# A change to a kernel

A Trainium2 kernel in raw Bass. Each change is traced through the code before it is run; then its result is given, and at the end why.

## The inputs

From the reference program:

~~~python
kernel_name = 'mk_gps_d2_gnn_r32_60f088'
~~~

The reference program's inputs, by name, type and shape:

~~~text
x: float32 [3125, 256]
src: int32 [50000]
dst: int32 [50000]
edge_type_6: int32 [50000]
edge_weight: float32 [50000]
L0_gnn_W: float32 [4, 256, 64]
L0_gnn_bias: float32 [4, 64]
L0_gnn_ln1_g: float32 [4, 64]
L0_gnn_ln1_b: float32 [4, 64]
L0_gnn_ln2_g: float32 [256]
L0_gnn_ln2_b: float32 [256]
L0_mix_Wqkv: float32 [256, 768]
L0_mix_Wout: float32 [256, 256]
L0_mix_gamma: float32 [256]
L0_ffn_Wr: float32 [256, 8]
L0_ffn_br: float32 [8]
L0_ffn_W1: float32 [8, 256, 256]
L0_ffn_b1: float32 [8, 256]
L0_ffn_g1: float32 [8, 256]
L0_ffn_be1: float32 [8, 256]
L0_ffn_m1: float32 [8, 256]
L0_ffn_v1: float32 [8, 256]
L0_ffn_W2: float32 [8, 256, 256]
L0_ffn_b2: float32 [8, 256]
L0_ffn_g2: float32 [8, 256]
L0_ffn_be2: float32 [8, 256]
L0_ffn_m2: float32 [8, 256]
L0_ffn_v2: float32 [8, 256]
L0_ffn_Wo: float32 [8, 256, 256]
L0_ffn_bo: float32 [8, 256]
L1_gnn_W: float32 [6, 256, 256]
L1_gnn_b: float32 [6, 256]
L1_gnn_in_proj_w: float32 [768, 256]
L1_gnn_in_proj_b: float32 [768]
L1_gnn_attn_out_w: float32 [256, 256]
L1_gnn_attn_out_b: float32 [256]
L1_gnn_proj_w: float32 [256, 256]
L1_gnn_proj_b: float32 [256]
L1_mix_ln1_w: float32 [256]
L1_mix_ln1_b: float32 [256]
L1_mix_Wx: float32 [256, 256]
L1_mix_bx: float32 [256]
L1_mix_Wq: float32 [32, 32]
L1_mix_Wk: float32 [32, 32]
L1_mix_Wv: float32 [32, 32]
L1_mix_Wo: float32 [256, 256]
L1_mix_bo: float32 [256]
L1_mix_ln2_w: float32 [256]
L1_mix_ln2_b: float32 [256]
L1_mix_W1: float32 [1024, 256]
L1_mix_b1: float32 [1024]
L1_mix_W2: float32 [256, 1024]
L1_mix_b2: float32 [256]
L1_ffn_router_w: float32 [32, 256]
L1_ffn_router_b: float32 [32]
L1_ffn_W1: float32 [32, 256, 64]
L1_ffn_b1: float32 [32, 64]
L1_ffn_W2: float32 [32, 64, 256]
L1_ffn_b2: float32 [32, 256]
~~~

## The kernel

This version passes the check below. Parts that the changes do not touch are left out, as marked.

~~~python
from contextlib import ExitStack
import numpy as np
import concourse.bass as bass
from concourse import mybir
F32 = mybir.dt.float32
I32 = mybir.dt.int32
U32 = mybir.dt.uint32
ALU = mybir.AluOpType
ACT = mybir.ActivationFunctionType
AX = mybir.AxisListType
NODES = 3125
D = 256
P = 125
TILES = NODES // P
# ... lines 15 to 18 left out
EDGES = 50000
ETILES = EDGES // P
EB = 8
EROWS = 100
EBLK = ETILES // EROWS
REL = 6
# ... lines 25 to 29 left out
EXP = 32
EH = 64
# ... lines 32 to 38 stand in the diff
LOOK = 4
TURNS = ETILES // EB
def gps_two_layers(nc, A, out):
    ctx = ExitStack()
    with ctx:
        def sb(name, shape, dt=F32):
            return ctx.enter_context(nc.sbuf_tensor(name, shape, dt))
        def sem(name):
            return ctx.enter_context(nc.semaphore(name))
        def dram(name, shape, dt=F32):
            return nc.dram_tensor(name, shape, dt, kind="Internal").ap()
        ps = [ctx.enter_context(nc.psum_tensor(f"bank{i}", [128, 512], F32)) for i in range(8)]
# ... lines 51 to 54 left out
        rows = sb("rows", [P, TILES * D])
        ident = sb("ident", [128, 128])
# ... lines 57 to 63 left out
        gather_col = (src0.bitcast(I32), src1.bitcast(I32))
        zeros = sb("zeros", [128, D + 1])
# ... lines 66 to 72 stand in the diff
        class Counted:
            def __init__(self, handle, base):
                self.sem, self.base = handle, base
        counts = {}
        def counted(name, total):
            if name not in counts:
                counts[name] = [sem(name), 0]
            handle, base = counts[name]
            counts[name][1] += total
            return Counted(handle, base)
        class Carver:
            def __init__(self):
                self.at = 0
# ... lines 86 to 92 left out
        def phase_end(e, n):
            e.drain().then_inc(phase_done, 1)
            e.wait_ge(phase_done, engines * n)
        job_done = sem("job_done")
        def job_end(e, n):
            e.drain().then_inc(job_done, 1)
            e.wait_ge(job_done, 3 * n)
        def weave(e, step, first, turns, pieces):
            with e.Fori(0, turns) as k:
                for u in range(EB):
                    step(e, first + k, u)
                    for piece in pieces.get(u, ()):
                        piece(k)
        paces = {n: sem(f"pace_{n}") for n in ("act", "pool", "dve", "pe")}
        def own(e, name):
            e.sem_inc(paces[name], 1)
        def tiles(e, body, n=2):
            turns = TILES // n
            with e.Fori(0, turns) as k:
                for u in range(n):
                    body(n * k + u, u, k)
            for u in range(TILES % n):
                body(n * turns + u, u, turns)
        def tiles_lagged(e, ahead, behind):
            ahead(0, 0, 0)
            with e.Fori(0, TILES // 2) as k:
                ahead(2 * k + 1, 1, k)
                behind(2 * k, 0, k)
                ahead(2 * k + 2, 0, k + 1)
                behind(2 * k + 1, 1, k)
            behind(TILES - 1, 0, TILES // 2)
        def col(ap, i, n=1):
            return ap[:, bass.ds(i, n)]
        def cm(v):
            return v.rearrange("(c p) n -> p c n", p=128)
        def as3(ap, b):
            return ap.rearrange("p (a b) -> p a b", b=b)
        def over(ap, n):
            return ap.unsqueeze(2).broadcast_to([ap.shape[0], ap.shape[1], n])
        def row_of(v, n, parts=128):
            return v.rearrange("(a n) -> a n", a=1).broadcast_to([parts, n])
# ... lines 134 to 144 left out
        class Norm:
            def __init__(s, src, dst, affine, nb=5, turned=True):
                s.src, s.dst, s.affine, s.nb, s.make_turned = src, dst, affine, nb, turned
                s.stats_ready = counted("ln_stats_ready", 1)
                s.rstd_ready = counted("ln_rstd_ready", 1)
                if turned:
                    s.stage_ready = counted("ln_stage_ready", TILES)
                    s.turned = counted("ln_turned", TILES + nb)
                    s.turned_out = counted("ln_turned_out", TILES + nb)
                c = Carver()
                c.at = NORM_AT
                s.st = c(P, TILES * 6)
                s.a, s.b, s.q, s.mean, s.var, s.rstd = [c(P, TILES) for _ in range(6)]
                s.stage = as3(c(P, nb * D), D)
                c.at += 4 * max(0, affine - 1)
                s.gcol, s.bcol = c(128, 2), c(128, 2)
# ... lines 161 to 174 left out
            def turn(s, e, t, u):
                e.wait_ge(s.stage_ready.sem, s.stage_ready.base + t + 1)
                e.wait_ge(s.turned_out.sem, s.turned_out.base + t + 1)
                e.transpose(ps[u][:, 0:P], s.stage[:, u, 0:128], ident[0:P, 0:P])
                e.transpose(ps[u][:, P:2 * P], s.stage[:, u, 128:256], ident[0:P, 0:P]).then_inc(s.turned.sem, 1)
# ... lines 180 to 203 left out
            def tensor(s, e):
                e.sem_inc(s.turned.sem, s.nb)
                tiles(e, lambda t, u, k: s.turn(e, t, u), s.nb)
# ... lines 207 to 213 left out
            def woven_tensor(s, e, step, first):
                e.sem_inc(s.turned.sem, s.nb)
                weave(e, step, first, TILES // s.nb, {2 * b + 1: [lambda k, b=b: s.turn(e, s.nb * k + b, b)] for b in range(s.nb)})
                s.turn(e, TILES - 1, 0)
            def woven_scalar(s, e, step, first):
                e.sem_inc(s.turned_out.sem, s.nb)
                weave(e, step, first, TILES // s.nb, {2 * b + 1: [lambda k, b=b: s.move(e, s.nb * k + b, b)] for b in range(s.nb)})
# ... lines 221 to 234 stand in the diff
                s.pick = as3(c(P, EB * P), P)
                s.sums = as3(c(P, EB * (D + 1)), D + 1)
                s.same = c(P, P)
                s.junk = c(P, P)
                s.count = c(P, 1)
                s.move = c(P, 1)
                s.gather_index = c(P, EB, I32)
                s.scatter_index = c(P, EB, I32)
                assert c.at <= JOBS_AT
# ... lines 244 to 248 left out
            def sync_turns(s, e, first, last):
                with e.Fori(first, last) as i:
                    for h in range(2):
                        e.wait_ge(s.picked.sem, s.picked.base + (i - 1) * EB + (h + 1) * (EB // 2))
                        s.sync_load(e, i, h)
            def pick_tile(s, e, i, u):
                n = i * EB + u
                if u % (EB // 2) == 0:
                    half = s.keys_loaded[u // (EB // 2)]
                    e.wait_ge(half.sem, half.base + 16 * (i + 1))
# ... lines 259 to 261 left out
                if s.la == 0:
                    e.tensor_scalar(s.pick[:, u, :], keys, col(key_col[0], n), col(weight_col, n),
                                    ALU.is_equal, ALU.mult)
                else:
                    e.tensor_scalar(s.pick[:, u, :], keys, col(key_col[1], n), None, ALU.is_equal)
                e.drain()
                e.wait_ge(s.retired.sem, s.retired.base + n + 1)
                e.tensor_tensor_reduce(out=s.junk, in0=s.same, in1=earlier[:, :], scale=1.0, scalar=0.0,
                                       op0=ALU.mult, op1=ALU.add, accum_out=s.count)
                e.tensor_copy(s.gather_index[:, u:u + 1], col(gather_col[s.la], n))
                e.drain()
                e.tensor_scalar(s.move, s.count, 1.0, col(spare_gap[s.la], n), ALU.min, ALU.mult)
                e.drain()
                e.tensor_tensor(s.scatter_index[:, u:u + 1], s.move, col(key_col[s.la], n), ALU.add)
                e.drain().then_inc(s.picked.sem, 1)
            def vector_start(s, e):
                e.sem_inc(s.retired.sem, 6)
                for u in range(LOOK):
                    s.pick_tile(e, 0, u)
            def vector_step(s, e, i, u):
                s.pick_tile(e, i + (u + LOOK) // EB, (u + LOOK) % EB)
            def vector_end(s, e):
# ... lines 284 to 290 stand in the diff
                                    zeros[:, 0:s.width].unsqueeze(1).broadcast_to([128, half // 128, s.width])
                                    ).then_inc(s.scattered[k].sem, 16)
            def gather(s, e, i, u):
                e.wait_ge(s.picked.sem, s.picked.base + i * EB + u + 1)
                own(e, "pool")
                e.indirect_dma_start(out=s.got[:, u, 0:D], out_offset=None, in_=s.table[:, :],
# ... lines 297 to 307 stand in the diff
                e.memset(s.got[:, :, D:D + 1], 1.0)
                e.drain()
                e.wait_ge(table_written, 16 * (s.la + 1))
                for u in range(LOOK):
                    s.gather(e, 0, u)
            def gpsimd_step(s, e, i, u):
                s.scatter(e, i, u)
                s.gather(e, i + (u + LOOK) // EB, (u + LOOK) % EB)
            def gpsimd_end(s, e):
                for u in range(EB):
# ... lines 318 to 325 stand in the diff
                n = i * EB + u
                e.wait_ge(s.picked.sem, s.picked.base + n + 1)
                e.wait_ge(s.gathered[u].sem, s.gathered[u].base + 16 * (i + 1))
                e.wait_ge(s.sums_out.sem, s.sums_out.base + n + 1)
                e.matmul(ps[4 + u % 2][0:P, 0:s.width], s.pick[:, u, :], s.got[:, u, 0:s.width],
                         start=True, stop=True).then_inc(s.merged.sem, 1)
            def scalar_start(s, e):
                e.sem_inc(s.sums_out.sem, 2)
            def scalar_step(s, e, i, u):
                n = i * EB + u
                e.wait_ge(s.merged.sem, s.merged.base + n + EB + 1)
                e.wait_ge(s.retired.sem, s.retired.base + n + 1)
                e.activation(s.sums[:, u, 0:s.width], ps[4 + u % 2][0:P, 0:s.width], ACT.Copy).then_inc(s.sums_out.sem, 1)
        class Project:
            def __init__(s, weights, at=0):
                s.staged = counted("prj_staged", TILES)
                s.turned = counted("prj_turned", TILES + 2)
                s.moved = counted("prj_moved", TILES + 2)
                s.product = counted("prj_product", TILES + 2)
                s.used = counted("prj_used", TILES + 2)
                s.w = weights
                c = Carver()
                c.at = at
                s.stage = as3(c(P, 2 * D), D)
                s.lt = c(128, 2 * 2 * P).rearrange("p (u c n) -> p u c n", u=2, c=2)
                s.end = c.at
# ... lines 352 to 361 left out
            def turn(s, e, t, u):
                e.wait_ge(s.staged.sem, s.staged.base + t + 1)
                e.wait_ge(s.moved.sem, s.moved.base + t + 1)
                e.transpose(ps[u][:, 0:P], s.stage[:, u, 0:128], ident[0:P, 0:P])
                e.transpose(ps[u][:, P:2 * P], s.stage[:, u, 128:256], ident[0:P, 0:P]).then_inc(s.turned.sem, 1)
            def multiply(s, e, t, u):
                e.wait_ge(s.moved.sem, s.moved.base + t + 3)
                e.wait_ge(s.used.sem, s.used.base + t + 1)
                for c in range(2):
                    mm = e.matmul(ps[2 + u][0:P, 0:D], s.lt[:, u, c, :], s.w[:, c, :],
                                  start=(c == 0), stop=(c == 1))
                mm.then_inc(s.product.sem, 1)
            def move(s, e, t, u):
# ... lines 375 to 384 stand in the diff
            def out(s, u):
                return ps[2 + u][0:P, 0:D]
            def woven_tensor(s, e, step, first):
                e.sem_inc(s.turned.sem, 2)
# ... lines 389 to 405 left out
        class Attend:
            def __init__(s, at, scale, wqkv, bias, w_out):
# ... lines 408 to 522 left out
            def woven_vector(s, e, step, first, maxed):
# ... lines 524 to 552 left out
                def spread(t, u, k):
# ... lines 554 to 605 left out
        c.at = JOBS_AT
# ... lines 607 to 613 left out
        prj0 = Project(att0.m, att0.end)
        c.at = prj0.end
# ... lines 616 to 638 stand in the diff
            y = rows[:, lo * D:hi * D]
            mean, rs = (over(z[:, lo * heads:hi * heads], w) for z in (g_mean, g_rs))
# ... lines 641 to 664 left out
        gsem = {x: sem(f"gate_{x}") for x in ("lt_ready", "logits", "shifted", "exp")}
# ... lines 666 to 670 left out
        RW = REL * (D + 1)
# ... lines 672 to 681 stand in the diff
        c.at = at
# ... lines 683 to 691 left out
        scores = c(P, REL * REL * HEADS)
# ... lines 693 to 701 stand in the diff
        w_qkv1 = as3(c(128, 2 * 768), 768)
# ... lines 703 to 708 left out
        c.at = prj3.end
# ... lines 710 to 713 left out
        mlp_hidden_at = c.at
# ... lines 715 to 721 stand in the diff
        w_ao = as3(c(128, 2 * D), D)
        w_pr = as3(c(128, 2 * D), D)
        prj1.w, prj2.w = w_ao, w_pr
# ... lines 725 to 729 left out
        c.at = mlp_weights_at
# ... lines 731 to 734 left out
        assert c.at <= att1.m_at
        c.at = mlp_hidden_at
# ... lines 737 to 743 stand in the diff
        b_1 = c(128, 16)
# ... lines 745 to 763 stand in the diff
        ohT = rows[0:EXP, 0:NODES]
# ... lines 765 to 768 left out
        PRJ3_AT = ATT1_AT + TILES // 2
        LN4_AT = PRJ3_AT + TILES // 4
# ... lines 771 to 777 stand in the diff
        @block.sync
        def _(sp):
            sp.dma_start(as3(x_cur[:, :], D), A["x"].rearrange("(t p) d -> p t d", p=P)).then_inc(x_loaded, 16)
            for r, n in enumerate(("src", "dst", "edge_type_6")):
                sp.dma_start(as3(raw_i[r], P), A[n].rearrange("(a q j) -> q a j", q=EROWS, j=P)).then_inc(edge_loaded, 16)
            sp.dma_start(as3(raw_w, P), A["edge_weight"].rearrange("(a q j) -> q a j", q=EROWS, j=P)).then_inc(edge_loaded, 16)
            sp.wait_ge(edge_ready, 1)
            for la, k in enumerate((src_f, key1_f)):
                sp.dma_start(key_row[la].rearrange("(a q j) -> q a j", q=EROWS, j=P), as3(k, P)).then_inc(rows_written, 16)
            sp.wait_ge(rows_written, 32)
            phase_end(sp, 1)
# ... lines 789 to 795 stand in the diff
                msg[0].sync_load(sp, 0, h)
# ... lines 797 to 813 stand in the diff
            sp.dma_start(w_r[:, :, :], cm(A["L0_ffn_Wr"])).then_inc(ffn0_loaded, 16)
# ... lines 815 to 820 stand in the diff
                    sp.wait_ge(we_used, 2 * k + u + 1)
# ... lines 822 to 825 left out
            sp.dma_start(ln[3].gcol, A["mix1_ln1_w"]).then_inc(mix1_loaded, 16)
            sp.dma_start(ln[3].bcol, A["mix1_ln1_b"]).then_inc(mix1_loaded, 16)
            sp.dma_start(ln[4].gcol, A["mix1_ln2_w"]).then_inc(mix1_loaded, 16)
# ... lines 829 to 847 left out
            sp.dma_start(w_m1[:, :, :], cm(A["mix1_W1_T"])).then_inc(mlp_loaded, 16)
# ... lines 849 to 865 stand in the diff
            tiles(sp, load_rel)
            phase_end(sp, 12)
            sp.dma_start(w_ao[:, :, :], cm(A["gnn1_ao_T"])).then_inc(prj_loaded, 16)
            sp.dma_start(w_pr[:, :, :], cm(A["gnn1_pr_T"])).then_inc(prj_loaded, 16)
# ... lines 870 to 883 stand in the diff
            sp.dma_start(out.rearrange("(t p) d -> p t d", p=P), as3(x_cur[:, :], D)).then_inc(out_written, 16)
            sp.wait_ge(out_written, 16)
        @block.gpsimd
        def _(pool):
# ... lines 888 to 907 left out
            weave(pool, msg[0].gpsimd_step, NORM0_AT, TURNS - 1 - NORM0_AT, {})
# ... lines 909 to 922 stand in the diff
            pool.drain().then_inc(gparts, 1)
# ... lines 924 to 952 left out
            pool.sem_inc(asem["agg_free"], 1)
            def rel_sum(t, u, k):
                pool.wait_ge(rel_agg_loaded, 32 * (t + 1))
                pool.wait_ge(asem["turned"], t + 1)
                pool.tensor_tensor(agsum[:, :, :], ag1[:, 0, :, 0:D], ag1[:, 1, :, 0:D], ALU.add)
                pool.tensor_tensor(counts7[:, 0:REL].unsqueeze(2), ag1[:, 0, :, D:D + 1], ag1[:, 1, :, D:D + 1], ALU.add)
                pool.drain().then_inc(asem["summed"], 1)
                pool.sem_inc(asem["agg_free"], 1)
            def rel_prod(t, u, k):
                pool.wait_ge(asem["qkv_out"], REL * (t + 3))
                for i, r in enumerate(POOL_RELS):
                    pool.wait_ge(asem["pool_prod_used"], len(POOL_RELS) * t + i + 1)
                    pool.tensor_tensor(as3(pprod[:, i % 2, :], D), QK[:, u, r:r + 1, 0:D].broadcast_to([P, REL, D]),
                                       QK[:, u, :, D:2 * D], ALU.mult).then_inc(asem["pool_prod"], 1)
# ... lines 967 to 972 left out
            ln[5].gpsimd(pool)
# ... lines 974 to 979 stand in the diff
        @block.scalar
        def _(act):
# ... lines 982 to 996 left out
                act.wait_ge(gsem["logits"], t + 1)
                own(act, "act")
                act.activation(ltg[:, u, :, :], xnT[:, :, bass.ds(t * P, P)], ACT.Copy).then_inc(gsem["lt_ready"], 1)
# ... lines 1000 to 1004 left out
            with act.Fori(0, MOE // 2) as k:
                for u in range(2):
                    with act.Fori(0, CHUNKS) as c_:
                        ex = 2 * k + u
                        g = ex * CHUNKS + c_
                        for layer in range(2):
                            dst = (h1, h2)[layer]
                            for j in range(4):
                                h, oc = j // 2, j % 2
# ... lines 1014 to 1035 left out
            def gelu(c_, j):
                h, oc = j // 8, j % 8
                off, n = HALVES[h]
                act.wait_ge(m1_mm, c_ * 16 + j + 1)
                act.activation(m_h[:, oc, off:off + n], ps[j % 4][:, 0:n], ACT.Gelu,
                               bias=b_m1[:, oc:oc + 1]).then_inc(m1_out, 1)
            with act.Fori(0, CHUNKS) as c_:
                for at, units, _ in MLP_PLAN:
# ... lines 1044 to 1059 stand in the diff
            phase_end(act, 11)
            act.sem_inc(asem["qkv_out"], 2 * REL)
            def rel_move(t, u, k):
                act.wait_ge(asem["turned"], t + 2)
                for b in range(3):
                    act.activation(aT[:, 4 * b:4 * b + 4, :], as3(ps[b][:, 0:4 * P], P), ACT.Copy).then_inc(asem["moved"], 1)
# ... lines 1066 to 1068 left out
                act.drain().then_inc(asem["moved"], 1)
# ... lines 1070 to 1097 left out
            def ro_fill(t, u, k):
# ... lines 1099 to 1111 stand in the diff
                for j in range(32):
# ... lines 1113 to 1119 left out
        def _(pe):
# ... lines 1121 to 1131 left out
            job_end(pe, 1)
# ... lines 1133 to 1139 stand in the diff
            pe.wait_ge(bn_ready, 1)
            pe.sem_inc(gsem["logits"], 2)
            def logits(t, u, k):
                pe.wait_ge(gsem["lt_ready"], t + 1)
# ... lines 1144 to 1146 left out
                mm.then_inc(gsem["logits"], 1)
# ... lines 1148 to 1150 left out
            with pe.Fori(0, MOE // 2) as k:
                for u in range(2):
                    pe.wait_ge(we_loaded[u], 48 * (k + 1))
                    own(pe, "pe")
                    with pe.Fori(0, CHUNKS) as c_:
                        g = (2 * k + u) * CHUNKS + c_
                        for layer in range(2):
                            for j in range(4):
                                h, oc = j // 2, j % 2
# ... lines 1160 to 1200 left out
            def hidden(c_, j):
                h, oc = j // 8, j % 8
# ... lines 1203 to 1208 left out
            def output(c_, i):
# ... lines 1210 to 1214 left out
                mm.then_inc(m2_mm, 1)
            with pe.Fori(0, CHUNKS) as c_:
                for at, units, y in MLP_PLAN:
                    step(pe, MLP_AT + MLP_TURNS * c_ + at // EB, at % EB)
                    for j in units:
# ... lines 1220 to 1237 stand in the diff
                                   start=(oc == 0), stop=(oc == 1))
            mm.then_inc(asem["fold"], 1)
            phase_end(pe, 11)
            pe.sem_inc(asem["turned"], 1)
            def rel_turn(t, u, k):
                pe.wait_ge(asem["summed"], t + 1)
# ... lines 1244 to 1248 left out
                pe.transpose(ps[7][0:REL + 1, 0:P], counts7, ident[0:P, 0:P]).then_inc(asem["turned"], 1)
            def rel_qkv(t, u, k):
                for r in range(REL):
                    pe.wait_ge(asem["moved"], 4 * t + 4)
# ... lines 1253 to 1268 left out
            ln[5].tensor(pe)
# ... lines 1270 to 1288 stand in the diff
                    h, pc = j // 16, j % 16
# ... lines 1290 to 1305 left out
        def _(v):
# ... lines 1307 to 1349 left out
            add_mix0(TILES - 1)
# ... lines 1351 to 1357 stand in the diff
                v.tensor_tensor(col(rows, t * D, D), prjg.out(u), gnn_rows[:, 0, :], ALU.add)
                v.drain().then_inc(prjg.used.sem, 1)
# ... lines 1360 to 1384 left out
            for i in (0, 1):
                b_, g_, be_, m_, _ = (bnp[:, 5 * i + q, :] for q in range(5))
# ... lines 1387 to 1393 left out
            v.wait_ge(gsem["logits"], TILES + 2)
# ... lines 1395 to 1461 left out
            def add_mlp(c_, i):
# ... lines 1463 to 1465 left out
                v.drain().then_inc(m2_out, 1)
# ... lines 1467 to 1470 left out
            with v.Fori(0, CHUNKS) as c_:
                for n, (at, _, _) in enumerate(MLP_PLAN):
# ... lines 1473 to 1478 stand in the diff
            v.tensor_copy(row_mask, ident[0:REL + 1, 0:REL])
# ... lines 1480 to 1543 left out
            v.wait_ge(ffn1_loaded, 96)
# ... lines 1545 to 1567 stand in the diff
                v.drain()
# ... lines 1569 to 1584 left out
def kernel(**inputs):
# ... lines 1586 to 1590 left out
    def cols(v):
# ... lines 1592 to 1627 left out
~~~

## The check

Each version is built for the chip and then run in the instruction-level simulator with its race detector on. The run must end, and the outputs must be finite and agree with the reference within bounds. A version can fail by a data race, a semaphore race, a deadlock, NaN or inf, wrong values, a read of memory that it has not written, or a refusal by the build. The simulator fills memory that was never written with NaN and refuses most reads of bytes that still belong to an earlier tile.

## Change 1, to the kernel above

~~~diff
--- before.py
+++ after.py
@@ -32,7 +32,7 @@
 HID = 1024
 EPS = 1e-5
 BN_EPS = 1e-3
-TABLES = 2
+TABLES = (4, 2)
 AGG_ROWS = (3328, 18944)
 WIDTH = (D, D + 1)
 SEGS = (NODES, REL * NODES)
@@ -66,7 +66,7 @@
         ARENA = 24300
         arena = sb("arena", [128, ARENA])
         xn_table = dram("xn_table", [NODES, D])
-        agg = [[dram(f"agg{la}_{k}", [AGG_ROWS[la], WIDTH[la]]) for k in range(TABLES)] for la in range(2)]
+        agg = [[dram(f"agg{la}_{k}", [AGG_ROWS[la], WIDTH[la]]) for k in range(TABLES[la])] for la in range(2)]
         key_row = [dram(f"key_row{la}", [EDGES]) for la in range(2)]
         JOBS_AT = 6400
         NORM_AT = ARENA - 1600
@@ -221,14 +221,14 @@
                 s.move(e, TILES - 1, 0)
         class Messages:
             def __init__(s, la, table):
-                s.la, s.table, s.width = la, table, WIDTH[la]
+                s.la, s.table, s.width, s.tables = la, table, WIDTH[la], TABLES[la]
                 s.keys_loaded = [counted(f"msg_keys_loaded{h}", 16 * TURNS) for h in range(2)]
                 s.picked = counted("msg_picked", ETILES)
                 s.merged = counted("msg_merged", ETILES + EB)
                 s.sums_out = counted("msg_sums_out", ETILES + 2)
                 s.retired = counted("msg_retired", ETILES + 6)
                 s.gathered = [counted(f"msg_gathered{u}", 16 * TURNS) for u in range(EB)]
-                s.scattered = [counted(f"msg_scattered{k}", 32 + 16 * (ETILES // TABLES)) for k in range(TABLES)]
+                s.scattered = [counted(f"msg_scattered{k}", 32 + 16 * (ETILES // s.tables)) for k in range(s.tables)]
                 c = Carver()
                 s.keys = c(128, EB * P)
                 s.got = as3(c(P, EB * (D + 1)), D + 1)
@@ -284,7 +284,7 @@
                 for u in range(EB - LOOK):
                     s.vector_step(e, TURNS - 1, u)
             def clear(s, e):
-                for k in range(TABLES):
+                for k in range(s.tables):
                     half = AGG_ROWS[s.la] // 2
                     for h in range(2):
                         e.dma_start(agg[s.la][k][h * half:(h + 1) * half, :].rearrange("(p a) d -> p a d", p=128),
@@ -297,11 +297,11 @@
                                      in_offset=bass.IndirectOffsetOnAxis(ap=s.gather_index[:, u:u + 1], axis=0)
                                      ).then_inc(s.gathered[u].sem, 16)
             def scatter(s, e, i, u):
-                table = s.scattered[u % TABLES]
+                table = s.scattered[u % s.tables]
                 e.wait_ge(s.sums_out.sem, s.sums_out.base + i * EB + u + 3)
-                e.wait_ge(table.sem, table.base + 32 + 16 * (i * (EB // TABLES) + u // TABLES))
+                e.wait_ge(table.sem, table.base + 32 + 16 * (i * (EB // s.tables) + u // s.tables))
                 e.sem_inc(s.retired.sem, 1)
-                e.indirect_dma_start(out=agg[s.la][u % TABLES][:, :], in_=s.sums[:, u, 0:s.width], in_offset=None,
+                e.indirect_dma_start(out=agg[s.la][u % s.tables][:, :], in_=s.sums[:, u, 0:s.width], in_offset=None,
                                      out_offset=bass.IndirectOffsetOnAxis(ap=s.scatter_index[:, u:u + 1], axis=0),
                                      compute_op=ALU.add).then_inc(table.sem, 16)
             def gpsimd_start(s, e):
@@ -318,8 +318,8 @@
                     s.scatter(e, TURNS - 1, u)
                     if u < EB - LOOK:
                         s.gather(e, TURNS - 1, u + LOOK)
-                for k in range(TABLES):
-                    e.wait_ge(s.scattered[k].sem, s.scattered[k].base + 32 + 16 * (ETILES // TABLES))
+                for k in range(s.tables):
+                    e.wait_ge(s.scattered[k].sem, s.scattered[k].base + 32 + 16 * (ETILES // s.tables))
             def tensor_start(s, e):
                 e.sem_inc(s.merged.sem, EB)
             def tensor_step(s, e, i, u):
@@ -375,10 +375,10 @@
                 e.wait_ge(s.turned.sem, s.turned.base + t + 3)
                 e.wait_ge(s.product.sem, s.product.base + t + 1)
                 e.activation(s.lt[:, u, :, :], as3(ps[u][:, 0:2 * P], P), ACT.Copy).then_inc(s.moved.sem, 1)
-            def tensor(s, e):
+            def tensor(s, e, turn=None):
                 e.sem_inc(s.turned.sem, 2)
                 e.sem_inc(s.product.sem, 2)
-                tiles_lagged(e, lambda t, u, k: s.turn(e, t, u), lambda t, u, k: s.multiply(e, t, u))
+                tiles_lagged(e, turn or (lambda t, u, k: s.turn(e, t, u)), lambda t, u, k: s.multiply(e, t, u))
             def scalar(s, e):
                 e.sem_inc(s.moved.sem, 2)
                 tiles(e, lambda t, u, k: s.move(e, t, u))
@@ -616,23 +616,26 @@
         m0_st = c(P, TILES * 6)
         m0_a, m0_b, m0_q, m0_mean, m0_var, m0_rstd = [c(P, TILES) for _ in range(6)]
         m0_stats, m0_root = sem("mix0_stats"), sem("mix0_root")
+        mix0_end = c.at
         assert c.at <= NORM_AT
         msg = [Messages(0, xn_table), Messages(1, xn_table)]
         prjg = Project(None, 0)
         c = Carver()
-        c.at = prjg.end
+        c.at = mix0_end
         w_gnn0 = as3(c(128, 2 * D), D)
         prjg.w = w_gnn0
         gnn_rows = as3(c(P, 5 * D), D)
-        ag0 = c(P, 4 * D).rearrange("p (u k d) -> p u k d", u=2, k=2)
+        assert c.at <= NORM_AT
+        c.at = prjg.end
+        ag0 = c(P, 2 * TABLES[0] * D).rearrange("p (u k d) -> p u k d", u=2, k=TABLES[0])
         NG = TILES * HEADS
         g_st = c(P, NG * 6)
         g_a, g_b, g_q, g_mean, g_var, g_rs = [c(P, NG) for _ in range(6)]
         g_half = c(P, NG)
+        assert c.at <= mix0_end
         DVE_TILES = 17
         gnn0_loaded = sem("gnn0_loaded")
         agg0_loaded = [sem(f"agg0_loaded{u}") for u in range(2)]
-        agg0_free = sem("agg0_free")
         gvar, grstd, gparts = sem("gnn0_var"), sem("gnn0_rstd"), sem("gnn0_parts")
         def gnn0_norm(e, which, lo, hi, heads):
             w = D // heads
@@ -672,10 +675,13 @@
         QW = 3 * D
         c = Carver()
         xnT_flat = xnT[:, :, :].rearrange("p c n -> p (c n)")
+        c.at = ARENA - 2 * 2 * QW
         w_rq = [as3(xnT_flat[:, r * 2 * QW:(r + 1) * 2 * QW] if r < 4 else c(128, 2 * QW), QW) for r in range(REL)]
+        c.at = 0
         b_all = edge_cols[0:REL + 1, 0:QW]
         row_mask = c(REL + 1, REL)
         at = c.at
+        c.at = JOBS_AT
         w_relT = as3(c(128, 2 * RD), RD)
         w_in = as3(c(128, 2 * QW), QW)
         b_relT = as3(c(128, 2 * REL), REL)
@@ -693,9 +699,10 @@
         sc24 = c(P, REL * HEADS)
         pbar = c(P, REL * HEADS)
         vsum = c(P, D)
+        assert c.at <= ARENA - 2 * 2 * QW
         POOL_RELS = (2, 3, 4, 5)
         rel_agg_loaded = sem("rel_agg_loaded")
-        asem = {x: sem(f"relatt_{x}") for x in ("w", "fold", "fold_out", "consts", "agg_free", "summed", "turned", "moved",
+        asem = {x: sem(f"relatt_{x}") for x in ("w", "b", "fold", "fold_out", "consts", "agg_free", "summed", "turned", "moved",
                                                 "qkv", "qkv_out", "attended", "pool_prod", "pool_prod_used", "shifted", "exp")}
         c = Carver()
         c.at = JOBS_AT
@@ -715,7 +722,7 @@
         attended1 = sem("attended1")
         mix1_loaded, blk_cleared, blk_loaded, fold_mm, fold_out, bias_mm = (sem(f"mix1_{n}") for n in (
             "loaded", "blk_cleared", "blk_loaded", "fold_mm", "fold_out", "bias_mm"))
-        prj1 = Project(None, 0)
+        prj1 = Project(None, NORM_AT - 5000)
         prj2 = Project(None, prj1.end)
         c = Carver()
         c.at = prj2.end
@@ -737,7 +744,7 @@
         m_h = as3(c(128, 8 * CHUNK), CHUNK)
         m_o = p3_tmp
         assert c.at <= NORM_AT
-        mlp_loaded, m1_mm, m1_out, m2_mm, m2_out = (sem(f"mlp_{n}") for n in ("loaded", "m1_mm", "m1_out", "m2_mm", "m2_out"))
+        mlp_loaded, mlp_ended, m1_mm, m1_out, m2_mm, m2_out = (sem(f"mlp_{n}") for n in ("loaded", "ended", "m1_mm", "m1_out", "m2_mm", "m2_out"))
         c = Carver()
         w_1 = as3(c(128, 2 * EXP * EH), EXP * EH)
         w_2 = as3(c(128, 16 * D), D)
@@ -745,19 +752,22 @@
         w_ro = as3(c(128, 2 * EXP), EXP)
         b_ro = c(P, EXP)
         b_2 = c(EXP, D)
+        assert c.at <= NORM_AT - 5000
         e_col = c(128, 16)
         e_col_i = c(128, 16, I32)
         iota32 = c(P, EXP)
         iota32_i = c(P, EXP, I32)
+        ro_l, ro_c = [c(P, TILES * EXP) for _ in range(2)]
+        ro_m, ro_f = [c(P, TILES) for _ in range(2)]
+        e_number, e_number_i = c(EXP, 1), c(EXP, 1, I32)
+        ones_ro = c(P, 128)
         lt_ro = c(128, 4 * P).rearrange("p (u c n) -> p u c n", u=2, c=2)
-        ro_l = as3(c(P, 2 * EXP), EXP)
-        ro_m = as3(c(P, 2 * 8), 8)
-        ro_i = as3(c(P, 2 * 8, U32), 8)
-        ro_f = c(P, 2)
-        ro_h = as3(c(P, 2 * EXP), EXP)
         e_h = as3(c(128, 16 * CHUNK), CHUNK)
         ffn1_loaded = sem("ffn1_loaded")
-        rsem = {x: sem(f"route_{x}") for x in ("consts", "cols", "lt_ready", "logits", "ready", "turned", "copied")}
+        rsem = {x: sem(f"route_{x}") for x in ("consts", "lt_ready", "logits", "diagonal", "spread", "copied", "numbers")}
+        RO_BANK = 16
+        ro_diag = rows[:, NODES:2 * NODES]
+        RO_PIECES = [(at, min(512, NODES - at)) for at in range(0, NODES, 512)]
         x_mm, x_relu, x_masked, x_y, x_yout = (sem(f"moe1_{n}") for n in ("unit", "relu", "masked", "y", "y_out"))
         e_hot = c(EXP, CHUNK)
         idxT = xn_whole[:, 0:NODES]
@@ -771,7 +781,8 @@
         MLP_AT = LN4_AT + TILES // 4
         MLP_TURNS = 3
         MLP_END = MLP_AT + MLP_TURNS * CHUNKS
-        assert MLP_END < TURNS
+        FOLD_AT = MLP_END + 1
+        assert FOLD_AT + 2 < TURNS
         MLP_OUTPUT = {9: 0, 12: 1, 17: 2, 19: 3, 21: 4}
         MLP_PLAN = [(n, (n,) if n < 16 else (), MLP_OUTPUT.get(n)) for n in range(MLP_TURNS * EB)]
         block = ctx.enter_context(nc.Block())
@@ -789,7 +800,11 @@
             sp.dma_start(w_qkv0[:, :, :], cm(A["L0_mix_Wqkv"])).then_inc(mix0_loaded, 16)
             sp.dma_start(w_out0[:, :, :], cm(A["L0_mix_Wout"])).then_inc(mix0_loaded, 16)
             sp.dma_start(gamma0, row_of(A["L0_mix_gamma"], D, P)).then_inc(mix0_loaded, 16)
+            sp.dma_start(w_gnn0[:, :, :], cm(A["gnn0_W"])).then_inc(gnn0_loaded, 16)
+            for i, n in enumerate(("L0_gnn_bias", "L0_gnn_ln1_g", "L0_gnn_ln1_b", "L0_gnn_ln2_g", "L0_gnn_ln2_b")):
+                sp.dma_start(gnn_rows[:, i, :], row_of(A[n], D, P)).then_inc(gnn0_loaded, 16)
             sp.wait_ge(mix0_loaded, 48)
+            sp.wait_ge(gnn0_loaded, 96)
             phase_end(sp, 2)
             sp.dma_start(xn_table.rearrange("(t p) d -> p t d", p=P), as3(xn[:, :], D)).then_inc(table_written, 16)
             for h in range(2):
@@ -797,17 +812,12 @@
             msg[0].sync_turns(sp, 1, TURNS)
             sp.wait_ge(table_written, 16)
             phase_end(sp, 3)
-            sp.dma_start(w_gnn0[:, :, :], cm(A["gnn0_W"])).then_inc(gnn0_loaded, 16)
-            for i, n in enumerate(("L0_gnn_bias", "L0_gnn_ln1_g", "L0_gnn_ln1_b", "L0_gnn_ln2_g", "L0_gnn_ln2_b")):
-                sp.dma_start(gnn_rows[:, i, :], row_of(A[n], D, P)).then_inc(gnn0_loaded, 16)
             def load_agg(t, u, k):
-                sp.wait_ge(agg0_free, t + 1)
-                for tb in range(TABLES):
+                sp.wait_ge(prjg.turned.sem, prjg.turned.base + t + 1)
+                for tb in range(TABLES[0]):
                     sp.dma_start(ag0[:, u, tb, :], agg[0][tb][bass.ds(t * P, P), :]).then_inc(agg0_loaded[u], 16)
             tiles(sp, load_agg)
-            sp.wait_ge(gnn0_loaded, 96)
             phase_end(sp, 4)
-            phase_end(sp, 5)
             for i, n in enumerate(("L0_ffn_b1", "L0_ffn_g1", "L0_ffn_be1", "L0_ffn_m1", "L0_ffn_v1",
                                    "L0_ffn_b2", "L0_ffn_g2", "L0_ffn_be2", "L0_ffn_m2", "L0_ffn_v2")):
                 sp.dma_start(bnp[:, i, :], A[n]).then_inc(ffn0_loaded, 16)
@@ -815,6 +825,7 @@
             sp.dma_start(br_row, row_of(A["L0_ffn_br"], MOE, P)).then_inc(ffn0_loaded, 16)
             sp.dma_start(bo_rows.rearrange("p e d -> p (e d)"), row_of(A["L0_ffn_bo"], MOE * D, P)).then_inc(ffn0_loaded, 16)
             sp.wait_ge(ffn0_loaded, 13 * 16)
+            phase_end(sp, 5)
             phase_end(sp, 6)
             with sp.Fori(0, MOE // 2) as k:
                 for u in range(2):
@@ -849,17 +860,19 @@
             sp.dma_start(w_m2[:, :, :], A["mix1_W2_T"].rearrange("(c p) n -> p c n", p=128)).then_inc(mlp_loaded, 16)
             sp.dma_start(b_m1, A["mix1_b1"]).then_inc(mlp_loaded, 16)
             sp.dma_start(b_m2, row_of(A["L1_mix_b2"], D, P)).then_inc(mlp_loaded, 16)
-            msg[1].sync_turns(sp, PRJ3_AT + 1, TURNS)
-            phase_end(sp, 10)
+            msg[1].sync_turns(sp, PRJ3_AT + 1, MLP_END + 1)
+            sp.wait_ge(mlp_ended, 1)
             sp.dma_start(w_relT[:, :, :], cm(A["gnn1_W_T"])).then_inc(asem["w"], 16)
             sp.dma_start(w_in[:, :, :], cm(A["gnn1_in_T"])).then_inc(asem["w"], 16)
             sp.dma_start(b_relT[:, :, :], cm(A["gnn1_b_T"])).then_inc(asem["w"], 16)
-            sp.dma_start(b_all[REL:REL + 1, :], row_of(A["L1_gnn_in_proj_b"], QW, 1)).then_inc(asem["w"], 16)
-            sp.wait_ge(asem["w"], 64)
+            msg[1].sync_turns(sp, MLP_END + 1, TURNS)
+            phase_end(sp, 10)
+            sp.dma_start(b_all[REL:REL + 1, :], row_of(A["L1_gnn_in_proj_b"], QW, 1)).then_inc(asem["b"], 16)
+            sp.wait_ge(asem["b"], 16)
             phase_end(sp, 11)
             def load_rel(t, u, k):
                 sp.wait_ge(asem["agg_free"], t + 1)
-                for tb in range(TABLES):
+                for tb in range(TABLES[1]):
                     sp.dma_start(ag1[:, tb, :, :], agg[1][tb][0:REL * NODES, :]
                                  .rearrange("(r n) d -> n r d", r=REL)[bass.ds(t * P, P), :, :]
                                  ).then_inc(rel_agg_loaded, 16)
@@ -870,14 +883,14 @@
             sp.dma_start(b_ao, row_of(A["L1_gnn_attn_out_b"], D, P)).then_inc(prj_loaded, 16)
             sp.dma_start(b_pr, row_of(A["L1_gnn_proj_b"], D, P)).then_inc(prj_loaded, 16)
             sp.wait_ge(prj_loaded, 64)
-            phase_end(sp, 13)
-            phase_end(sp, 14)
-            phase_end(sp, 15)
             for d_, n in ((w_1, cm(A["ffn1_W1"])), (w_2, A["ffn1_W2"].rearrange("(c p) n -> p c n", p=128)), (w_ro, cm(A["ffn1_router_T"]))):
                 sp.dma_start(d_[:, :, :], n).then_inc(ffn1_loaded, 16)
             sp.dma_start(b_1, A["ffn1_b1"]).then_inc(ffn1_loaded, 16)
             sp.dma_start(b_ro, row_of(A["L1_ffn_router_b"], EXP, P)).then_inc(ffn1_loaded, 16)
             sp.dma_start(b_2, A["L1_ffn_b2"]).then_inc(ffn1_loaded, 16)
+            phase_end(sp, 13)
+            phase_end(sp, 14)
+            phase_end(sp, 15)
             sp.wait_ge(ffn1_loaded, 96)
             phase_end(sp, 16)
             phase_end(sp, 17)
@@ -909,14 +922,6 @@
             msg[0].gpsimd_end(pool)
             phase_end(pool, 3)
             pool.memset(g_half, -0.5)
-            pool.sem_inc(agg0_free, 2)
-            def add_tables(t, u, k):
-                pool.wait_ge(agg0_loaded[u], 32 * (k + 1))
-                pool.wait_ge(prjg.turned.sem, prjg.turned.base + t + 1)
-                pool.tensor_tensor(prjg.stage[:, u, :], ag0[:, u, 0, :], ag0[:, u, 1, :], ALU.add).then_inc(prjg.staged.sem, 1)
-                pool.wait_ge(prjg.staged.sem, prjg.staged.base + t + 1)
-                pool.sem_inc(agg0_free, 1)
-            tiles(pool, add_tables)
             pool.wait_ge(gvar, 1)
             pool.tensor_tensor(g_rs, g_var, g_half, ALU.pow).then_inc(grstd, 1)
             gnn0_norm(pool, 1, DVE_TILES, TILES, HEADS)
@@ -974,6 +979,8 @@
             phase_end(pool, 15)
             pool.iota(e_col_i, [[2, 16]], base=0, channel_multiplier=0)
             pool.iota(iota32_i, [[1, EXP]], base=0, channel_multiplier=0)
+            pool.iota(e_number_i, [[0, 1]], base=0, channel_multiplier=1)
+            pool.memset(ones_ro, 1.0)
             pool.drain().then_inc(rsem["consts"], 1)
             phase_end(pool, 16)
             phase_end(pool, 17)
@@ -1044,16 +1051,20 @@
                     step(act, MLP_AT + MLP_TURNS * c_ + at // EB, at % EB)
                     for j in units:
                         gelu(c_, j)
-            weave(act, step, MLP_END, TURNS - MLP_END, {})
+            job_end(act, 6)
+            weave(act, step, MLP_END, 1, {})
+            act.sem_inc(asem["fold_out"], 2)
+            for i in range(2 * REL):
+                step(act, FOLD_AT + i // EB, i % EB)
+                r, ic = i // 2, i % 2
+                act.wait_ge(asem["fold"], i + 1)
+                act.activation(w_rq[r][:, ic, 0:512], ps[2 * (i % 2)][:, :], ACT.Copy)
+                act.activation(w_rq[r][:, ic, 512:QW], ps[2 * (i % 2) + 1][:, 0:D], ACT.Copy).then_inc(asem["fold_out"], 1)
+            for u in range(2 * REL % EB, EB):
+                step(act, FOLD_AT + 1, u)
+            weave(act, step, FOLD_AT + 2, TURNS - FOLD_AT - 2, {})
             act.preload_act_table(ACT.Exp)
             phase_end(act, 10)
-            act.sem_inc(asem["fold_out"], 2)
-            for r in range(REL):
-                for ic in range(2):
-                    i = 2 * r + ic
-                    act.wait_ge(asem["fold"], i + 1)
-                    act.activation(w_rq[r][:, ic, 0:512], ps[2 * (i % 2)][:, :], ACT.Copy)
-                    act.activation(w_rq[r][:, ic, 512:QW], ps[2 * (i % 2) + 1][:, 0:D], ACT.Copy).then_inc(asem["fold_out"], 1)
             act.wait_ge(asem["fold"], 2 * REL + 1)
             act.activation(b_all[0:REL, 0:512], ps[4][0:REL, :], ACT.Copy)
             act.activation(b_all[0:REL, 512:QW], ps[5][0:REL, 0:D], ACT.Copy)
@@ -1099,13 +1110,11 @@
                 act.wait_ge(rsem["logits"], t + 1)
                 own(act, "act")
                 act.activation(lt_ro[:, u, :, :], xnT[:, :, bass.ds(t * P, P)], ACT.Copy).then_inc(rsem["lt_ready"], 1)
-            def ro_copy(t, u, k):
-                act.wait_ge(rsem["turned"], t + 1)
-                own(act, "act")
-                act.activation(ohT[:, bass.ds(t * P, P)], ps[2 + u][0:EXP, 0:P], ACT.Copy)
-                act.activation(idxT[:, bass.ds(t * P, P)], ps[4 + u][:, 0:P], ACT.Copy).then_inc(rsem["copied"], 1)
-            act.sem_inc(rsem["copied"], 2)
-            tiles_lagged(act, ro_fill, ro_copy)
+            tiles(act, ro_fill)
+            for i, (at, n) in enumerate(RO_PIECES):
+                act.wait_ge(rsem["spread"], i + 1)
+                act.activation(idxT[:, at:at + n], ps[i][:, 0:n], ACT.Copy)
+            act.drain().then_inc(rsem["numbers"], 1)
             phase_end(act, 16)
             act.sem_inc(x_relu, 4)
             with act.Fori(0, CHUNKS) as c_:
@@ -1133,7 +1142,15 @@
             prj0.woven_tensor(pe, msg[0].tensor_step, PRJ0_AT)
             weave(pe, msg[0].tensor_step, NORM0_AT, TURNS - NORM0_AT, {})
             phase_end(pe, 3)
-            prjg.tensor(pe)
+            def turn_tables(t, u, k):
+                pe.wait_ge(agg0_loaded[u], 16 * TABLES[0] * (k + 1))
+                pe.wait_ge(prjg.moved.sem, prjg.moved.base + t + 1)
+                for c_ in range(2):
+                    for tb in range(TABLES[0]):
+                        mm = pe.matmul(ps[u][:, c_ * P:(c_ + 1) * P], ag0[:, u, tb, c_ * 128:(c_ + 1) * 128],
+                                       ident[0:P, 0:P], start=(tb == 0), stop=(tb == TABLES[0] - 1), skip_group_check=True)
+                mm.then_inc(prjg.turned.sem, 1)
+            prjg.tensor(pe, turn_tables)
             phase_end(pe, 4)
             ln[1].tensor(pe)
             phase_end(pe, 5)
@@ -1220,18 +1237,23 @@
                         hidden(c_, j)
                     if y is not None:
                         output(c_, y)
-            weave(pe, step, MLP_END, TURNS - MLP_END, {})
+            job_end(pe, 6)
+            pe.sem_inc(mlp_ended, 1)
+            weave(pe, step, MLP_END, 1, {})
+            pe.wait_ge(asem["w"], 48)
+            for i in range(2 * REL):
+                step(pe, FOLD_AT + i // EB, i % EB)
+                r, ic = i // 2, i % 2
+                pe.wait_ge(asem["fold_out"], i + 1)
+                for lo, hi, b in ((0, 512, 2 * (i % 2)), (512, QW, 2 * (i % 2) + 1)):
+                    for oc in range(2):
+                        mm = pe.matmul(ps[b][:, 0:hi - lo], w_relT[:, oc, r * D + ic * 128:r * D + (ic + 1) * 128],
+                                       w_in[:, oc, lo:hi], start=(oc == 0), stop=(oc == 1))
+                mm.then_inc(asem["fold"], 1)
+            for u in range(2 * REL % EB, EB):
+                step(pe, FOLD_AT + 1, u)
+            weave(pe, step, FOLD_AT + 2, TURNS - FOLD_AT - 2, {})
             phase_end(pe, 10)
-            pe.wait_ge(asem["w"], 64)
-            for r in range(REL):
-                for ic in range(2):
-                    i = 2 * r + ic
-                    pe.wait_ge(asem["fold_out"], i + 1)
-                    for lo, hi, b in ((0, 512, 2 * (i % 2)), (512, QW, 2 * (i % 2) + 1)):
-                        for oc in range(2):
-                            mm = pe.matmul(ps[b][:, 0:hi - lo], w_relT[:, oc, r * D + ic * 128:r * D + (ic + 1) * 128],
-                                           w_in[:, oc, lo:hi], start=(oc == 0), stop=(oc == 1))
-                    mm.then_inc(asem["fold"], 1)
             for lo, hi, b in ((0, 512, 4), (512, QW, 5)):
                 for oc in range(2):
                     mm = pe.matmul(ps[b][0:REL, 0:hi - lo], b_relT[:, oc, :], w_in[:, oc, lo:hi],
@@ -1270,19 +1292,20 @@
             phase_end(pe, 15)
             pe.wait_ge(ffn1_loaded, 96)
             pe.sem_inc(rsem["logits"], 2)
-            def ro_logits(t, u, k):
+            def ro_logits(bank, t, u):
                 pe.wait_ge(rsem["lt_ready"], t + 1)
-                pe.wait_ge(rsem["ready"], t + 1)
                 for c_ in range(2):
-                    mm = pe.matmul(ps[u][0:P, 0:EXP], lt_ro[:, u, c_, :], w_ro[:, c_, :], start=(c_ == 0), stop=(c_ == 1))
+                    mm = pe.matmul(col(ps[bank][0:P, :], (t - bank * RO_BANK) * EXP, EXP), lt_ro[:, u, c_, :], w_ro[:, c_, :],
+                                   start=(c_ == 0), stop=(c_ == 1), skip_group_check=True)
                 mm.then_inc(rsem["logits"], 1)
-            def ro_turn(t, u, k):
-                pe.wait_ge(rsem["ready"], t + 3)
-                pe.wait_ge(rsem["copied"], t + 1)
-                pe.transpose(ps[2 + u][0:EXP, 0:P], ro_h[:, u, :], ident[0:P, 0:P])
-                pe.matmul(ps[4 + u][:, 0:P], ro_f[:, u:u + 1].broadcast_to([P, 128]), ident[0:P, 0:P],
-                          start=True, stop=True).then_inc(rsem["turned"], 1)
-            tiles_lagged(pe, ro_logits, ro_turn)
+            for bank, first, last in ((0, 0, RO_BANK), (1, RO_BANK, TILES)):
+                with pe.Fori(0, (last - first) // 2) as k:
+                    for u in range(2):
+                        ro_logits(bank, first + 2 * k + u, u)
+            ro_logits(1, TILES - 1, 0)
+            pe.wait_ge(rsem["diagonal"], 1)
+            for i, (at, n) in enumerate(RO_PIECES):
+                pe.matmul(ps[i][:, 0:n], ones_ro, ro_diag[:, at:at + n], start=True, stop=True).then_inc(rsem["spread"], 1)
             phase_end(pe, 16)
             with pe.Fori(0, CHUNKS) as c_:
                 for j in range(32):
@@ -1351,7 +1374,6 @@
             weave(v, step, NORM0_AT + TILES // 2, TURNS - 1 - NORM0_AT - TILES // 2, {})
             msg[0].vector_end(v)
             phase_end(v, 3)
-            v.wait_ge(gnn0_loaded, 96)
             v.sem_inc(prjg.used.sem, 2)
             def gnn0_rows(t, u, k):
                 v.wait_ge(prjg.product.sem, prjg.product.base + t + 3)
@@ -1473,6 +1495,7 @@
                     step(v, MLP_AT + MLP_TURNS * c_ + at // EB, at % EB)
                     if n and MLP_PLAN[n - 1][2] is not None:
                         add_mlp(c_, MLP_PLAN[n - 1][2])
+            job_end(v, 6)
             weave(v, step, MLP_END, TURNS - 1 - MLP_END, {})
             msg[1].vector_end(v)
             phase_end(v, 10)
@@ -1545,23 +1568,32 @@
             v.wait_ge(rsem["consts"], 1)
             v.tensor_copy(e_col, e_col_i)
             v.tensor_copy(iota32, iota32_i)
+            v.tensor_copy(e_number, e_number_i)
             v.drain()
             v.tensor_scalar(e_col[EH:128, :], e_col[EH:128, :], 1.0, None, ALU.add)
-            v.sem_inc(rsem["ready"], 2)
-            def route(t, u, k):
-                v.wait_ge(rsem["logits"], t + 3)
-                v.wait_ge(rsem["copied"], t + 1)
-                v.tensor_tensor(ro_l[:, u, :], ps[u][0:P, 0:EXP], b_ro, ALU.add)
-                v.drain()
-                v.max(ro_m[:, u, :], ro_l[:, u, :])
-                v.drain()
-                v.max_index(ro_i[:, u, :], ro_m[:, u, :], ro_l[:, u, :])
-                v.drain()
-                v.tensor_copy(ro_f[:, u:u + 1], ro_i[:, u, 0:1])
-                v.drain()
-                v.tensor_scalar(ro_h[:, u, :], iota32, ro_f[:, u:u + 1], None, ALU.is_equal)
-                v.drain().then_inc(rsem["ready"], 1)
-            tiles(v, route)
+            v.tensor_scalar(iota32, iota32, -1.0, float(EXP), ALU.mult, ALU.add)
+            v.drain()
+            v.wait_ge(rsem["logits"], TILES + 2)
+            l3, c3 = as3(ro_l, EXP), as3(ro_c, EXP)
+            for bank, first, last in ((0, 0, RO_BANK), (1, RO_BANK, TILES)):
+                n = last - first
+                v.tensor_tensor(l3[:, first:last, :], as3(ps[bank][0:P, 0:n * EXP], EXP),
+                                b_ro.unsqueeze(1).broadcast_to([P, n, EXP]), ALU.add)
+            v.drain()
+            v.tensor_reduce(ro_m, l3, AX.X, ALU.max)
+            v.drain()
+            v.tensor_tensor(c3, l3, over(ro_m, EXP), ALU.is_equal)
+            v.drain()
+            v.tensor_tensor(c3, c3, iota32.unsqueeze(1).broadcast_to([P, TILES, EXP]), ALU.mult)
+            v.drain()
+            v.tensor_reduce(ro_f, c3, AX.X, ALU.max)
+            v.drain()
+            v.tensor_scalar(ro_f, ro_f, -1.0, float(EXP), ALU.mult, ALU.add)
+            v.drain()
+            v.tensor_tensor(as3(ro_diag, P), ident[0:P, 0:P].unsqueeze(1).broadcast_to([P, TILES, P]), over(ro_f, P), ALU.mult)
+            v.drain().then_inc(rsem["diagonal"], 1)
+            v.wait_ge(rsem["numbers"], 1)
+            v.tensor_scalar(ohT, idxT[0:EXP, :], e_number, None, ALU.is_equal)
             phase_end(v, 16)
             v.sem_inc(x_yout, 5)
             with v.Fori(0, CHUNKS) as c_:
~~~

### Trace

1. Hunks in order.
 - `TABLES = (4, 2)`; `agg`, `s.scattered`, `clear`, `scatter` and `gpsimd_end` use per-layer counts.
 - `Project.tensor` takes an optional `turn`.
 - `w_gnn0` and `gnn_rows` move to `mix0_end`; `ag0` holds four tables; `agg0_free` goes.
 - `w_rq[4..5]` go to the arena top, `w_relT`/`w_in` to `JOBS_AT`; semaphore `b` is added.
 - `prj1` moves to `NORM_AT - 5000`; `mlp_ended` is added.
 - Routing buffers and semaphores are replaced; `FOLD_AT` is added.
 - sync: gnn0, ffn0, fold and ffn1 loads are moved; `load_agg` now waits on `prjg.turned`.
 - gpsimd: `add_tables` goes; an iota and a memset are added.
 - scalar, tensor: the fold is woven into phase 10; routing is restructured; `turn_tables` is new.
 - vector: a wait goes, `job_end(v, 6)` is added, routing is batched.

2. Four scatter tables. Layer 0: `msg_scattered{k}` gets 2 clears × 16 = 32, plus 16 × 100 = 1600, so 1632, which equals the total given to `counted`. At i=0, u=0..3 wait for 32; u=4 waits for 32+16 on table 0, which u=0 supplies; at i=1, u=0 the wait is 32+16*2, met by u=0 and u=4. At i=49, u=7: 32+16*(98+1), leaving the last increment for `gpsimd_end` at 1632. Layer 1 has k=0,1 with base 1632 and total 32+3200. The counts agree.

3. `turn_tables` operands. `ag0[:, u, tb, c_*128:...]` is a stationary [125, 128], `ident[0:P, 0:P]` a moving [125, 125], the output [128, 125] in `ps[u]`. The `start` of c_=1 clears the bank's written-bits, but the c_=0 group is already complete, and the Trainium skill's PSUM page says the bits are cleared, not the data. The sum of four tables, transposed, is the result wanted.

4. Is `ag0` overwritten while being read? `load_agg(t)` waits for `prjg.turned` ≥ base+t+1. `tensor` adds 2 first, so t=0,1 go at once; t=2 needs base+3, which the last matmul of turn 0 gives. Matmuls complete in program order, so slot 0 is free. `agg0_loaded[u]` reaches 64 per round, and `16 * TABLES[0] * (k + 1)` = 64, 128, ... asks for all four loads. Tile 24 uses u=0, k=12: 832 = 13*64. This closes.

5. What left with `add_tables`? Its waits on `agg0_loaded` and `prjg.turned`, the `agg0_free` increments, and `.then_inc(prjg.staged.sem, 1)`, 25 times. `turn_tables` neither waits on nor increments `staged`. Does anything still account for those 25? `Project.__init__` still runs `s.staged = counted("prj_staged", TILES)` for `prjg`, and `counted` does `counts[name][1] += total` on one shared semaphore with a cumulative base.

6. Run the bases. `prj0` is made first: base 0. `prjg` follows: base 25. `prj3` and `prj1`, `prj2` (`prj1 = Project(None, NORM_AT - 5000)`) come after: the first of them has base 50. Actual increments: `prj0` gives 25 and `prjg` now gives 0. The earlier version met base 50 exactly with add_tables' 25, so another unseen source would have made it overshoot.

7. Follow the next project's tile 0. `Project.turn` has `e.wait_ge(s.staged.sem, s.staged.base + t + 1)`: it needs 51 while the semaphore stands at 25. Could staging alone lift it by 26? Only 25 tiles are staged for that project, so at most 50 can be reached without help from a later project. The staging lines are left out, but the stage has two slots. A later project's staging cannot substitute, since its phase follows this engine's blocked stream. So PE waits for ever at the first turn of the layer-1 projection woven into phase 10, and `phase_end(…, 10)` is never met. Even if staging ran unthrottled, 50 < 51.

8. Does `prjg` itself escape? Its `turn` is replaced, so its own `staged` is not waited on. `turned`, `moved`, `product` and `used` keep their 27 increments: 2 + 25 on `turned` from PE. Those bases hold.

9. Remaining places. `w_rq[4..5]`: `c.at` = 24300 - 3072 = 21228, two of 1536 end at 24300 exactly, within the arena. `ag0`: `prjg.end` = 512 + 500 = 1012, plus 2048 is 3060; the rest depends on `HEADS`, and an assert guards it.

10. Woven fold. Steps: `MLP_END` whole, `FOLD_AT` u=0..7, `FOLD_AT+1` u=0..3 with i=8..11, then u=4..7, then the rest; PE and ACT match. Banks 0..3 are the fold's, 4 and 5 the messages'. SP waits for `mlp_ended` after loading keys up to turn `MLP_END`; vector steps before `job_end(v, 6)` pick at most into turn `MLP_END`, so no cycle arises there. `asem["w"]` counts three loads, 48.

11. Routing. `ro_logits` covers tiles 0..15 in bank 0 (512 columns) and 16..24 in bank 1; the `u` slots alternate with t. `iota32` becomes 32-index, the maximum picks the lowest winning index, and `ro_f` is 32 minus it. Seven pieces use banks 0..6, after `diagonal`, which follows the vector reads of the logits. `ro_diag` ends at column 6250 of 6400. `ones_ro` is written by gpsimd before `rsem["consts"]`, and vector passes that before raising `diagonal`. This holds.

12. The ffn0 loads now overlap phase 5, and the ffn1 loads phases 13 to 15. The other tenants of those bytes are in left-out lines, so no finding rests on them; the printed assert puts the ffn1 weights below `NORM_AT - 5000`, where `prj1` begins.

13. Weighing: step 7 is certain on every schedule and is a missing count, not a timing matter. Nothing printed suggests a build refusal before it. The forecast is that the run will stop in layer 1, with TensorE waiting for `prj_staged` to reach 51 and every other engine waiting behind it.

Verdict before the run: it deadlocks (chance of passing: 4 in 100).

### Result

The version failed with a data race.

~~~text
RaceCondition: Single-core race (core 0)
WRITE(arena) without proper synchronization with prior op READ(arena) that updates msg_scattered0 to 48, but this WRITE only waited on msg_scattered0 >= 32.
Prior Instruction I-469 :  PL DMACopy out=[dt.float32@agg0_0_set:[[256, 3328], [1, 256]]] in=[dt.float32@arena_set+4056:[[24300, 125], [1, 256]], dt.int32@arena_set+6372:[[24300, 125], [1, 1]], R[Pool_last_index_467]] queue=qPoolDynamic mode=Copy oob_is_err=True cce_op=AluOpType.add single_packet=False ant_dge_precooked=False  update:S[msg_scattered0]+=16
Current Instruction I-7090 : DVE TensorTensor out=[dt.int32@arena_set+6372:[[24300, 125], [1, 1]]] in=[dt.float32@arena_set+6363:[[24300, 125], [1, 1]], dt.float32@edge_cols_set:R[DVE_tmp_7062][[2800, 125], [1, 1]]] op=AluOpType.add 
~~~

## Trying a fix

The prior read is Pool's scatter of tile 0: `sums` slot 0 at 4056, `scatter_index` slot 0 at 6372; it raises `msg_scattered0` to 48. The write is DVE's `scatter_index` for tile 8. `pick_tile` waits for `retired` 9; six given at the start leave three, from scatters 0 to 2. With two tables scatter 2 waited for 48. With `TABLES = (4, 2)` tile 4 is the first to do so, hence only >= 32. `scalar_step` has the same wait on `retired` before it writes `sums`. The head start must be `EB - s.tables`, in the increment and the total, which keeps four tables and layer 1's six. Step 7's fault is a second one: the 25 `prj_staged` counts that `prjg` reserves went with `add_tables`, so TensorE must supply them.

~~~diff
--- before.py
+++ after.py
@@ -227,5 +227,5 @@
                 s.merged = counted("msg_merged", ETILES + EB)
                 s.sums_out = counted("msg_sums_out", ETILES + 2)
-                s.retired = counted("msg_retired", ETILES + 6)
+                s.retired = counted("msg_retired", ETILES + EB - s.tables)
                 s.gathered = [counted(f"msg_gathered{u}", 16 * TURNS) for u in range(EB)]
                 s.scattered = [counted(f"msg_scattered{k}", 32 + 16 * (ETILES // s.tables)) for k in range(s.tables)]
@@ -276,5 +276,5 @@
                 e.drain().then_inc(s.picked.sem, 1)
             def vector_start(s, e):
-                e.sem_inc(s.retired.sem, 6)
+                e.sem_inc(s.retired.sem, EB - s.tables)
                 for u in range(LOOK):
                     s.pick_tile(e, 0, u)
@@ -1151,4 +1151,5 @@
                                        ident[0:P, 0:P], start=(tb == 0), stop=(tb == TABLES[0] - 1), skip_group_check=True)
                 mm.then_inc(prjg.turned.sem, 1)
+            pe.sem_inc(prjg.staged.sem, TILES)
             prjg.tensor(pe, turn_tables)
             phase_end(pe, 4)
~~~

In layer 0 tile 8 now needs five retirements, so scatter 4 has waited for 48 on table 0. Four starting credits still cover picks 0 to 3, and each scatter retires before its gather waits for the next pick. The base for layer 1 becomes 404, as incremented. `prj_staged` reaches 50 between phases. The shorter lead could close a cycle in left-out woven pieces, and moved buffers could overlap left-out tenants; both are less likely than a pass. Chance of passing: 72 in 100.

The patched version failed with a data race.

~~~text
RaceCondition: Single-core race (core 0)
READ(arena) without proper synchronization with prior op WRITE(arena) which is Pool instruction #825, but this READ is only synchronized with Pool instructions through #824.
Prior Instruction I-801 :  PL Memset wait:S[phase_done]>=15 out=[dt.float32@arena_set+4260:[[24300, 125], [1, 100]]] mode=Const constant=3204448256 
Current Instruction I-803 :  PL TensorTensor wait:S[gnn0_var]>=1 out=[dt.float32@arena_set+4160:[[24300, 125], [1, 100]]] in=[dt.float32@arena_set+4060:[[24300, 125], [1, 100]], dt.float32@arena_set+4260:[[24300, 125], [1, 100]]] op=AluOpType.pow  update:S[gnn0_rstd]++1
~~~

### A second try, on top of the first

The first try's faults did not show again: the run now reaches layer 0's phase 4, and a third fault shows that the scatter race hid. I-801 is Pool's `pool.memset(g_half, -0.5)`, Pool instruction 825, which writes 100 columns at 4260. I-803 is Pool's `pow` into `g_rs`; it reads those columns and is synchronized with Pool only through 824. Its one wait is `gvar`, which says nothing of Pool's memset. The deleted `add_tables` stood between them. Its `pool.wait_ge(prjg.staged.sem, ...)` waited for Pool instructions later than the memset, and so covered it by the way. Program order on Pool is not completion. A `pool.drain()` after the memset supplies the missing wait, as `gpsimd_start` does after its memset, and needs no new count.

~~~diff
--- before.py
+++ after.py
@@ -923,4 +923,5 @@
             phase_end(pool, 3)
             pool.memset(g_half, -0.5)
+            pool.drain()
             pool.wait_ge(gvar, 1)
             pool.tensor_tensor(g_rs, g_var, g_half, ALU.pow).then_inc(grstd, 1)
~~~

The drain finishes the memset before `pow` reads `g_half`, and nothing waits on a new count. Pool's other printed memsets, `ones_ro` among them, already have a drain before their use, and the new routing steps on the vector engine are drained one by one. What remains open is later: the moved weight loads against left-out tenants in phases 5 and 13 to 15, and the woven fold in phase 10. A pass is more likely than not. Chance of passing: 77 in 100.

The patched version passed the check.

The passing run confirms all three repairs together: seed, staged count and drain; none was tested alone, nor was the patched version run on a chip. The patch cures the faults and keeps four tables. It gives up two tiles of layer 0's lead: pick n now waits for scatter n − 4 to pass its wait on its table, where it waited for scatter n − 6 before. "The first try's faults did not show again" is loose: the `prj_staged` shortage had never shown, and only this run passed its place.

## Why change 1 failed

`retired` is raised between a scatter's wait on its table and its issue, so it proves only the landing of the scatter one table round earlier. Reuse comes `EB` tiles later, so the seed may be at most `EB - s.tables`. Six was that number for two tables.

Two more rules follow from the runs and the code. A count reserved in a shared cumulative semaphore must be delivered. The check wants a completion wait or an explicit drain between a Pool write and a later Pool read of the same bytes; the deleted loop had given such a wait to `g_half`.

These rules come from the code and the messages. A chip is exposed to the scatter race: the Trainium skill's PSUM page says sequencer-only instructions wait for dispatch, not completion, and its DMA page makes the full semaphore the completion signal. For `g_half` the exposure is not shown: the Trainium skill's GPSIMD page describes stale reads of partitions that a different core wrote, while the memset and the `pow` both cover 125 partitions from partition 0, so each core reads what it wrote itself. No run on a chip showed corruption.

The trace in hindsight. Step 2 stopped too early. It recounted the `scattered` totals but never traced `retired`, whose increment sits between the wait and the scatter in the same function. Running n = 8 against the seed would have shown the gap.

Step 5's list of the waits that left with `add_tables` is incomplete: it names those on `agg0_loaded` and `prjg.turned` and omits `pool.wait_ge(prjg.staged.sem, ...)`. It also asked only about counts, not about what the waits ordered. It missed that this wait stood between `pool.memset(g_half, -0.5)` and the `pow`.

Step 13 ranked the `prj_staged` shortage first, but both races lie in layer 0, before any layer-1 projection. The shortage (51 needed, at most 50 available) stands by arithmetic, though no run showed it. The patched version has TensorE add the 25 counts.

To carry over. When the number of rotating scatter tables changes, recompute every seed or lag that lets a later issue stand for an earlier completion. Run the first reuse of each buffer against the wait that proves its DMA landed. When a loop is deleted, list both the counts it supplied and the earlier writes its waits happened to cover.
